# A change to a kernel

A Trainium2 kernel in raw Bass for eight cores. Each change is traced through the code before it is run; then its result is given, and at the end why.

## The inputs

From the reference program:

~~~python
kernel_name = 'mk_recurrent_d1_jaxref_4096_94b1a7'
def setup_inputs(seed: int = 0):
    np.random.seed(seed)
    _w = jnp.asarray
    def _L0_attn_setup():
        import jax, jax.numpy as jnp
        import numpy as np
        N_HEADS = 32
        N_KV_HEADS = 16
        N_EMBD = 4096
        HEAD_DIM = N_EMBD // N_HEADS
        GROUPS = N_HEADS // N_KV_HEADS
        KV_DIM = N_KV_HEADS * HEAD_DIM
        SCALE = 1.0 / np.sqrt(np.float32(N_HEADS))
        key = jax.random.key(seed)
        ks = jax.random.split(key, 4)
        B, T, C = (1, 2048, N_EMBD)
        s = 1.0 / np.sqrt(np.float32(C))
        return {'x': jax.random.normal(ks[0], (B, T, C), dtype=jnp.float32), 'Wq': jax.random.normal(ks[1], (C, C), dtype=jnp.float32) * s, 'bq': jnp.zeros((C,), dtype=jnp.float32), 'Wk': jax.random.normal(ks[2], (KV_DIM, C), dtype=jnp.float32) * s, 'bk': jnp.zeros((KV_DIM,), dtype=jnp.float32), 'Wv': jax.random.normal(ks[3], (KV_DIM, C), dtype=jnp.float32) * s, 'bv': jnp.zeros((KV_DIM,), dtype=jnp.float32)}
    _L0_attn_in = _L0_attn_setup()
    def _L0_ffn_setup():
        import jax, jax.numpy as jnp
        import numpy as np
        R = 16
        ALPHA = 32
        SCALING = ALPHA / R
        E = 8
        TOP_K = 2
        key = jax.random.key(seed)
        ks = jax.random.split(key, 5)
        B, S, D = (4, 2048, 4096)
        x = jax.random.normal(ks[0], (B, S, D), dtype=jnp.float32)
        base_W = jax.random.normal(ks[1], (D, D), dtype=jnp.float32) * 0.02
        router_W = jax.random.normal(ks[2], (E, D), dtype=jnp.float32) * 0.02
        lora_A = jax.random.normal(ks[3], (E, D, R), dtype=jnp.float32) * 0.02
        lora_B = jax.random.normal(ks[4], (E, R, D), dtype=jnp.float32) * 0.02
        return {'x': x, 'base_W': base_W, 'router_W': router_W, 'lora_A': lora_A, 'lora_B': lora_B}
    _L0_ffn_in = _L0_ffn_setup()
    _d = {
        "L0_attn_x": _L0_attn_in["x"],
        "L0_attn_Wq": _L0_attn_in["Wq"],
        "L0_attn_bq": _L0_attn_in["bq"],
        "L0_attn_Wk": _L0_attn_in["Wk"],
        "L0_attn_bk": _L0_attn_in["bk"],
        "L0_attn_Wv": _L0_attn_in["Wv"],
        "L0_attn_bv": _L0_attn_in["bv"],
        "L0_ffn_base_W": _L0_ffn_in["base_W"],
        "L0_ffn_router_W": _L0_ffn_in["router_W"],
        "L0_ffn_lora_A": _L0_ffn_in["lora_A"],
        "L0_ffn_lora_B": _L0_ffn_in["lora_B"],
    }
    _x0 = _d["L0_attn_x"]
    _d["L0_attn_x"] = jax.random.normal(jax.random.fold_in(jax.random.key(seed), 1), (4, 2048, 4096), dtype=_x0.dtype)
    del _x0
    return _d
~~~

## The kernel

This version passes the check below. Parts that the changes do not touch are left out, as marked.

~~~python
import numpy as np
import ml_dtypes
import concourse.bass as bass
import concourse.mybir as mybir
from concourse.bass_utils import run_bass_kernel_spmd
from contextlib import ExitStack
F32 = mybir.dt.float32
BF16 = mybir.dt.bfloat16
AF = mybir.ActivationFunctionType
ALU = mybir.AluOpType
AX = mybir.AxisListType
T = 2048
C = 4096
NCH = 32
NH = 8
SCALE = 1.0 / float(np.sqrt(np.float32(32)))
EPS = 1e-5
NEG = -1e30
G = 5
NHALF = NH * 48
NPT = 24
NPTT = 24
NT = 8
LAG = 8.0
LAST_LAG = 4.0
NF = NH * 16
NSTEP = NH * 32
def step_of(s):
    r = s % 32
    pair = r // 4
    return s // 32, pair if r % 2 else 15 - pair, (r // 2) % 2
def halves_of(s):
    i, qb, _ = step_of(s)
    r = s % 32
    first = 48 * i + r + (r + 1) // 2
    nk = 128 * (qb + 1)
    return [(first + h, k, min(nk, k + 1024)) for h, k in enumerate(range(0, nk, 1024))]
def step_of_half(n):
    r = n % 48
    return 32 * (n // 48) + (2 * (r // 3) + (1 if r % 3 == 2 else 0))
def max_no(s):
    return sum(3 if len(halves_of(r)) == 2 else 1 for r in range(s + 1))
def ring_places(blocks):
    place, older, pos, owner = [], [], 0, [None] * blocks
    for n in range(NHALF):
        _, k0, k1 = next(h for h in halves_of(step_of_half(n)) if h[0] == n)
        w = (k1 - k0) // 128
        if pos + w > blocks:
            pos = 0
        place.append(pos)
        older.append(sorted({o for o in owner[pos:pos + w] if o is not None}))
        owner[pos:pos + w] = [n] * w
        pos += w
    return place, older
def base_row(f):
    return f // 16, (15 - f % 16 // 2) if f % 2 == 0 else f % 16 // 2
def base_no(i, m):
    return 16 * i + (2 * (15 - m) if m >= 8 else 2 * m + 1)
def ts_order(i):
    return (0, 1, 2, 3) if i == 0 else (3, 0, 2, 1)
def kvq_no(tile):
    kind, i, ts = tile[0:3]
    at = ts_order(i).index(ts)
    if i == 0:
        return 4 * at + {"K": 0, "V": 1, "Q": 2}[kind] + (tile[3] if kind == "Q" else 0)
    if kind == "Q":
        return 16 * i + 8 + 4 * (at // 2) + 2 * tile[3] + at % 2
    return 16 * i + {"K": at, "V": 4 + at}[kind]
def v_no(i, ts):
    return 4 * i + ts_order(i).index(ts)
def build_order():
    kvq = []
    for p in range(1, NH):
        tiles = [("K", p, ts) for ts in ts_order(p)] + [("V", p, ts) for ts in ts_order(p)]
        tiles += [("Q", p, ts, j) for pair in ((3, 0), (2, 1)) for j in range(2) for ts in pair]
# ... lines 76 to 79 left out
        last = f >= NF - 16
        lead = 1 if last else (3 * p) // 7 + f % 2
        for k in range(2):
            at = max(0, 32 * (f // 16) + 4 * p + 2 * (f % 2) - lead + k * last)
            base_at.setdefault(at, []).append((("F",) + base_row(f), k))
    pt_older, ptt_older = ring_places(NPT)[1], ring_places(NPTT)[1]
    items, soon, late, put = [], [], [], set()
    clock, vector_free, scalar_free, exp_end = 0.0, 0.0, 0.0, {}
    def put_item(it):
        nonlocal clock
        if it[0] == "X" and it[2] == 0 and it[1] >= 4:
            put_needed(("O", it[1] - 4))
        items.append(it)
        put.add(it)
        if it[0] == "O":
            clock = max(clock, exp_end[halves_of(it[1])[-1][0]] + 3.0) + 0.06 * (step_of(it[1])[1] + 1)
        elif it[0] == "S":
            clock = max(clock, exp_end.get(halves_of(it[1])[it[2]][0] - 2, 0.0) + 0.2)
            clock += (halves_of(it[1])[it[2]][2] - halves_of(it[1])[it[2]][1]) / 2400.0
    def put_ready():
        soon.sort()
        while soon and soon[0][0] <= clock:
            put_item(soon.pop(0)[1])
    def put_needed(it):
        soon.sort()
        while it not in put:
            put_item(soon.pop([e[1][0] for e in soon].index(it[0]))[1])
    def put_piece(tile, k):
        nonlocal clock
        put_ready()
        if tile[0] == "F" and k == 0 and base_no(*tile[1:]) >= G:
            f = base_no(*tile[1:]) - G
            put_needed(("O", 32 * (f // 16) + 4 * (f % 16 // 2) + 2 + f % 2))
        put_item(("P", tile, k))
        clock += 1.75
        late[:] = [(c - 1, it) for c, it in late]
        while late and late[0][0] <= 0:
            put_item(late.pop(0)[1])
        if tile[0] == "V" and k == 3:
            late.append((1, ("VT", tile[1], tile[2])))
    def free_for(n):
        steps = [step_of_half(q) for m in (pt_older[n - 2] if n >= 2 else []) for q in ptt_older[m] + [m - NT]]
        for t in range(max(steps + [-1]) + 1):
            put_needed(("O", t))
        if n >= 2:
            t = step_of_half(n - 2)
            put_needed(("X", t, n - 2 - halves_of(t)[0][0]))
# ... lines 127 to 174 left out
    def begin(tile):
        b = last.index(min(last))
        bank[tile], prev[tile] = b, holder[b]
        last[b], holder[b] = 10 ** 6, tile
    def end(tile):
        ends[tile] = pieces - 1
        last[bank[tile]] = ends[tile]
    for ts in range(4):
        for tile in [("K", 0, ts), ("V", 0, ts), ("Q", 0, ts, 0), ("Q", 0, ts, 1)]:
# ... lines 184 to 187 left out
    for it in items:
# ... lines 189 to 195 left out
def build_program():
    nc = bass.Bass("TRN2", target_bir_lowering=False)
    xb = nc.dram_tensor("xb", [4, 128, NCH, 512], F32, kind="ExternalInput")
    wkqv = nc.dram_tensor("wkqv", [33, 128, 4096], F32, kind="ExternalInput")
    wf = nc.dram_tensor("wf", [NH, 128, 8192], F32, kind="ExternalInput")
    lBi = nc.dram_tensor("lBi", [NH, 128, 256], F32, kind="ExternalInput")
    rti = nc.dram_tensor("rti", [128, 256], F32, kind="ExternalInput")
    bqi = nc.dram_tensor("bqi", [128, 16], F32, kind="ExternalInput")
    bki = nc.dram_tensor("bki", [128, 8], F32, kind="ExternalInput")
    bvi = nc.dram_tensor("bvi", [128, 8], F32, kind="ExternalInput")
    idbi = nc.dram_tensor("idbi", [128, 128], BF16, kind="ExternalInput")
    idfi = nc.dram_tensor("idfi", [8, 8], F32, kind="ExternalInput")
    maski = nc.dram_tensor("maski", [128, 128], BF16, kind="ExternalInput")
    xsel = nc.dram_tensor("xsel", [NH, T, 256], F32, kind="ExternalInput")
    out = nc.dram_tensor("out", [NH, T, 256], F32, kind="ExternalOutput")
    ORDER = build_order()
    ENDS, BANK, PREV = count_order(ORDER)
    with ExitStack() as stack:
        en = stack.enter_context
        xn = en(nc.sbuf_tensor("xn", [128, 4, NCH, 512], BF16))
        wr = [en(nc.sbuf_tensor("wr%d" % r, [128, 4096], BF16)) for r in range(2)]
        wfs = en(nc.sbuf_tensor("wfs", [128, 8192], BF16))
        kT = [en(nc.sbuf_tensor("kT%d" % r, [128, T], BF16)) for r in range(2)]
        vt = [en(nc.sbuf_tensor("vt%d" % r, [128, T], BF16)) for r in range(2)]
        qT = [en(nc.sbuf_tensor("qT%d" % j, [128, T], BF16)) for j in range(2)]
        pp = en(nc.sbuf_tensor("pp", [128, 128 * (NPT + NPTT)], BF16))
        midgT = en(nc.sbuf_tensor("midgT", [128, T], BF16))
        gt = en(nc.sbuf_tensor("gt", [128, G * 256], F32))
        vT = en(nc.sbuf_tensor("vT", [128, 512], BF16))
        lB = en(nc.sbuf_tensor("lB", [128, 256], BF16))
        idb = en(nc.sbuf_tensor("idb", [128, 128], BF16))
        ones = en(nc.sbuf_tensor("ones", [128, 32], BF16))
        idf = en(nc.sbuf_tensor("idf", [8, 8], F32))
        maskn = en(nc.sbuf_tensor("maskn", [128, 128], BF16))
        bq = en(nc.sbuf_tensor("bq", [128, 16], F32))
        bk = en(nc.sbuf_tensor("bk", [128, 8], F32))
        bv = en(nc.sbuf_tensor("bv", [128, 8], F32))
        konst = en(nc.sbuf_tensor("konst", [128, 1], F32))
        negm = en(nc.sbuf_tensor("negm", [128, 12], F32))
        rsum = en(nc.sbuf_tensor("rsum", [128, 12], F32))
        rcp = en(nc.sbuf_tensor("rcp", [128, 4], F32))
        PT, PT_OLD = ring_places(NPT)
        PTT, PTT_OLD = ring_places(NPTT)
# ... lines 239 to 252 left out
        S = en(nc.psum_tensor("S", [128, 2048], F32))
        Ob = en(nc.psum_tensor("Ob", [128, 512], F32))
        pj = [en(nc.psum_tensor("pj%d" % b, [128, 512], F32)) for b in range(3)]
        Tb = pj[2]
        Tb16 = Tb.bitcast(BF16)
        sums, sqs = S[:, 1024:1536], S[:, 1536:2048]
        sem = {}
        for n in (["const_in", "cast_in", "konst_set", "sq_done", "sq_used", "p32_v", "p32_s", "mean_mm",
                   "ln_row", "ln_act", "xn_op", "lg_mm", "lg_ev", "gate_v", "gate_s", "mid_mm", "mid_done",
                   "pj_mm", "kvq_free", "s_mm", "masked", "max_done", "exp_done", "t_mm", "t_ev", "o_mm",
                   "sum_done", "rcp_done", "o_ev", "th_done", "g_done", "lb_in", "v_in"] + ["t_in%d" % n for n in range(NT)]
                  + ["xin%d" % n for n in range(16)]
                  + ["wr%d_in%d" % (r, k) for r in range(2) for k in range(4)]
                  + ["wf_in0", "wf_in1", "la_in0", "la_in1"]
                  + ["preset%d" % n for n in range(8)]
                  + ["out_st%d" % n for n in range(G)]):
            sem[n] = en(nc.semaphore(n))
        def ring_no(tile):
            kind, i = tile[0], tile[1]
            if i == 0:
                return {"K": 0, "V": 1}[kind]
            return {"K": 4 * i - 2, "V": 4 * i - 1, "Q": 4 * i + (tile[3] if kind == "Q" else 0)}[kind]
        def ring_chunks(k):
            return [8 * m + 2 * k + c for m in range(4) for c in range(2)]
        def av_ready(n):
            return sem["t_in%d" % (n % NT)], 16 * (n // NT + 1)
        def probs(n, k0, k1):
            return pp[:, 128 * PT[n]:128 * PT[n] + k1 - k0]
        def probs_t(n, k0, k1):
            return pp[:, 128 * (NPT + PTT[n]):128 * (NPT + PTT[n]) + k1 - k0]
        def block(ts):
            return slice(512 * ts, 512 * ts + 512)
        def tensor_program(E):
            def wait_bank(tile):
                old = PREV[tile]
                if old is not None and old[0] == "F":
                    E.wait_ge(sem["g_done"], base_no(old[1], old[2]) + 2)
                elif old is not None:
                    E.wait_ge(sem["kvq_free"], kvq_no(old) + 1)
            def proj_piece(tile, k):
                ts, dst = tile[2], pj[BANK[tile]]
                if tile[0] == "Q" and tile[1] == 0:
                    w, n = wfs[:, 4096 * tile[3]:4096 * (tile[3] + 1)], 0
                    insem = sem["wf_in%d" % tile[3]]
                else:
                    n = ring_no(tile) // 2
                    w, insem = wr[ring_no(tile) % 2], sem["wr%d_in%d" % (ring_no(tile) % 2, k)]
                E.wait_ge(insem, 16 * (n + 1))
                if k == 0:
                    wait_bank(tile)
                chunks = ring_chunks(k) if tile[1] > 0 else range(8 * k, 8 * k + 8)
                for no, ch in enumerate(chunks):
                    if tile == ("K", 0, ts) and ch % 4 == 0:
                        E.wait_ge(sem["xn_op"], 16 * ts + 2 * (ch // 4) + 2)
                    m = nc.tensor.matmul(dst[:, :], w[:, 128 * ch:128 * ch + 128], xn[:, ts, ch, :],
                                         start=(k == 0 and no == 0), stop=(k == 3 and no == 7))
                m.then_inc(sem["pj_mm"], 1)
            def base_piece(tile, k):
                _, i, tb = tile
                dst = pj[BANK[tile]][:, 0:256]
                E.wait_ge(sem["wf_in%d" % k], 16 + 64 * (i + 1))
                if k == 0:
                    wait_bank(tile)
                for ch in range(16 * k, 16 * k + 16):
                    m = nc.tensor.matmul(dst, xn[:, tb // 4, ch, 128 * (tb % 4):128 * (tb % 4) + 128], wfs[:, 256 * ch:256 * ch + 256],
                                     start=(ch == 0), stop=False)
                if k == 1:
                    E.wait_ge(sem["lb_in"], 16 * (i + 1))
                    if i == 0 and tb == 15:
                        E.wait_ge(sem["mid_done"], 4)
                    m = nc.tensor.matmul(dst, midgT[:, 128 * tb:128 * tb + 128], lB[:, :], start=False, stop=True)
                m.then_inc(sem["pj_mm"], 1)
            def statistics(ts, e):
                n = 8 * ts + e
# ... lines 327 to 337 left out
            def means(ts):
                E.wait_ge(sem["p32_v"], ts + 1)
                E.wait_ge(sem["p32_s"], ts + 1)
                nc.tensor.matmul(sums, mean, p32[0], start=True, stop=True)
                nc.tensor.matmul(sqs, mean, p32[1], start=True, stop=True).then_inc(sem["mean_mm"], 1)
            def low_rank(ts):
                if ts == 2:
                    E.wait_ge(sem["ln_row"], 6 * 3 + 3)
                for ch in range(NCH):
                    if ts == 0 and ch % 16 == 0:
                        E.wait_ge(sem["la_in%d" % (ch // 16)], 16)
                    w = lA[ch // 16][:, 128 * (ch % 16):128 * (ch % 16) + 128]
                    m = nc.tensor.matmul(S[:, block(ts)], w, xn[:, ts, ch, :], start=(ch == 0), stop=(ch == NCH - 1))
                m.then_inc(sem["mid_mm"], 1)
            E.wait_ge(sem["konst_set"], 3)
# ... lines 353 to 355 left out
            for ts in range(4):
                for n, tile in enumerate([("K", 0, ts), ("V", 0, ts)]):
# ... lines 358 to 361 left out
                    if tile == ("K", 0, 3):
                        E.wait_ge(sem["cast_in"], 16)
                        for ch in range(NCH):
                            for t4 in range(4):
                                m = nc.tensor.matmul(Ob[32 * t4:32 * t4 + 8, :], rt[:, 8 * ch:8 * ch + 8], xn[:, t4, ch, :],
                                                     start=(ch == 0), stop=(ch == NCH - 1))
                        m.then_inc(sem["lg_mm"], 1)
                if ts == 3:
                    E.wait_ge(sem["lg_ev"], 4)
                    E.wait_ge(sem["const_in"], 16 * 6)
                    for tc in range(16):
                        m = nc.tensor.transpose(Tb[:, 8 * tc:8 * tc + 8], lgT[:, 128 * tc:128 * tc + 128], idf[:, :])
                    m.then_inc(sem["t_mm"], 1)
                for k in range(4):
                    proj_piece(("Q", 0, ts, 0), k)
                    if k == 0 and ts < 3:
# ... lines 378 to 380 left out
                if ts == 3:
                    for r in range(2):
                        E.wait_ge(sem["gate_v"], 10)
                        E.wait_ge(sem["t_ev"], r + 1)
                        for b in range(8):
                            tc = 8 * r + b
                            m = nc.tensor.transpose(Tb16[:, 128 * b:128 * b + 128], wrep[:, 128 * tc:128 * tc + 128], idb[:, :])
                        m.then_inc(sem["t_mm"], 1)
                low_rank(ts)
            E.wait_ge(sem["t_ev"], 3)
            for it in ORDER:
                if it[0] == "P":
# ... lines 393 to 395 left out
                        proj_piece(it[1], it[2])
                elif it[0] == "S":
                    s, h = it[1], it[2]
                    i, qb, j = step_of(s)
                    n, k0, k1 = halves_of(s)[h]
                    if h == 0:
                        E.wait_ge(sem["kvq_free"], max(kvq_no(("K", i, t)) for t in range(qb // 4 + 1)) + 1)
                        E.wait_ge(sem["kvq_free"], kvq_no(("Q", i, qb // 4, j)) + 1)
                    if n < 2:
                        E.wait_ge(sem["mid_done"], 4)
                    else:
                        E.wait_ge(sem["exp_done"], n - 1)
                    slot = S[:, 1024 * (n % 2):1024 * (n % 2) + 1024]
                    for k in range(k0, k1, 512):
                        e = min(k1, k + 512)
                        m = nc.tensor.matmul(slot[:, k - k0:e - k0], qT[j][:, 128 * qb:128 * qb + 128],
                                             kT[i % 2][:, k:e], start=True, stop=True)
                    m.then_inc(sem["s_mm"], 1)
                elif it[0] == "O":
                    s = it[1]
                    i, qb, j = step_of(s)
                    E.wait_ge(sem["v_in"], 16 * max(v_no(i, t) + 1 for t in range(qb // 4 + 1)))
                    if s > 0:
                        E.wait_ge(sem["o_ev"], s)
                    for n, k0, k1 in halves_of(s):
                        E.wait_ge(*av_ready(n))
                        for k in range(k0, k1, 128):
                            m = nc.tensor.matmul(Ob[:, 0:128],
                                                 probs_t(n, k0, k1)[:, k - k0:k - k0 + 128], vt[i % 2][:, k:k + 128],
                                                 start=(k == 0), stop=(k == 128 * qb))
                    m.then_inc(sem["o_mm"], 1)
        def vector_program(E):
            nc.vector.memset(konst[:, :], EPS).then_inc(sem["konst_set"], 1)
            nc.vector.memset(ones[:, :], 1.0).then_inc(sem["konst_set"], 1)
            nc.vector.memset(mean, 1.0 / (32 * C)).then_inc(sem["konst_set"], 1)
            for ts in range(4):
                r0 = 6 * ts
                E.wait_ge(sem["sq_used"], 8 * ts + 8)
                nc.vector.tensor_copy(p32[0], sums).then_inc(sem["p32_v"], 1)
                E.wait_ge(sem["mean_mm"], ts + 1)
                nc.vector.tensor_copy(m32, sums).then_inc(sem["ln_row"], 1)
                E.wait_ge(sem["ln_row"], r0 + 1)
                nc.vector.tensor_mul(v32, m32, m32).then_inc(sem["ln_row"], 1)
                E.wait_ge(sem["ln_row"], r0 + 2)
                nc.vector.tensor_sub(v32, sqs, v32).then_inc(sem["ln_row"], 1)
                E.wait_ge(sem["ln_row"], r0 + 3)
                nc.vector.tensor_scalar(v32, v32, 0.0, None, ALU.max).then_inc(sem["ln_row"], 1)
                E.wait_ge(sem["ln_act"], 2 * ts + 2)
                nc.vector.tensor_copy(rb, r32).then_inc(sem["ln_row"], 1)
                nc.vector.scalar_tensor_tensor(mb, m32, -1.0, r32, ALU.mult, ALU.mult).then_inc(sem["ln_row"], 1)
                E.wait_ge(sem["ln_row"], r0 + 6)
                for q in range(8):
                    xq = xn[:, ts, 4 * q:4 * q + 4, :]
                    n = 16 * ts + 2 * q
                    nc.vector.tensor_mul(xq, xq, rb.unsqueeze(1).to_broadcast([128, 4, 512])).then_inc(sem["xn_op"], 1)
                    E.wait_ge(sem["xn_op"], n + 1)
                    nc.vector.tensor_add(xq, xq, mb.unsqueeze(1).to_broadcast([128, 4, 512])).then_inc(sem["xn_op"], 1)
                    if ts == 0 and q == 0:
                        E.wait_ge(sem["const_in"], 16 * 6)
                        nc.vector.tensor_scalar(bq[:, :], bq[:, :], SCALE, None, ALU.mult).then_inc(sem["konst_set"], 1)
                        nc.vector.tensor_scalar(bv[:, :], bv[:, :], 0.5, None, ALU.mult).then_inc(sem["konst_set"], 1)
            E.wait_ge(sem["lg_mm"], 1)
            for t4 in range(4):
                nc.vector.tensor_copy(lgT[:, block(t4)], Ob[32 * t4:32 * t4 + 8, :]).then_inc(sem["lg_ev"], 1)
            E.wait_ge(sem["t_mm"], 1)
            nc.vector.tensor_copy(lgn, Tb[:, 0:128]).then_inc(sem["t_ev"], 1)
            E.wait_ge(sem["t_ev"], 1)
            e8 = "p (c e) -> p c e"
            lgn3, l03, kp3, ex3 = (a.rearrange(e8, e=8) for a in (lgn, l0, kp, ex))
            nc.vector.tensor_reduce(m1, lgn3, AX.X, ALU.max).then_inc(sem["gate_v"], 1)
            E.wait_ge(sem["gate_v"], 1)
            nc.vector.tensor_sub(l03, lgn3, m1.unsqueeze(2).to_broadcast([128, 16, 8])).then_inc(sem["gate_v"], 1)
            E.wait_ge(sem["gate_v"], 2)
            nc.vector.tensor_scalar(kp, l0, 0.0, None, ALU.is_ge).then_inc(sem["gate_v"], 1)
            E.wait_ge(sem["gate_v"], 3)
            nc.vector.scalar_tensor_tensor(kp, kp, NEG, l0, ALU.mult, ALU.add).then_inc(sem["gate_v"], 1)
            E.wait_ge(sem["gate_v"], 4)
            nc.vector.tensor_reduce(m2, kp3, AX.X, ALU.max).then_inc(sem["gate_v"], 1)
# ... lines 474 to 481 left out
            nc.vector.tensor_mul(kp3, ex3, iv.unsqueeze(2).to_broadcast([128, 16, 8])).then_inc(sem["g_done"], 1)
            E.wait_ge(sem["g_done"], 1)
# ... lines 484 to 486 left out
                E.wait_ge(sem["t_mm"], r + 2)
                nc.vector.tensor_copy(wbig[:, 1024 * r:1024 * r + 1024], Tb16[:, :]).then_inc(sem["t_ev"], 1)
            E.wait_ge(sem["t_ev"], 3)
# ... lines 490 to 492 left out
            for it in ORDER:
                if it[0] == "S":
# ... lines 495 to 498 left out
                    c = 3 * (s % 4)
                    E.wait_ge(sem["s_mm"], n + 1)
                    if s >= 4 and h == 0:
                        E.wait_ge(sem["exp_done"], halves_of(s - 4)[-1][0] + 1)
                    if h == both:
                        diag = S[:, 1024 * (n % 2) + k1 - k0 - 128:1024 * (n % 2) + k1 - k0]
                        nc.vector.tensor_add(diag, diag, maskn[:, :]).then_inc(sem["masked"], 1)
                        E.wait_ge(sem["masked"], s + 1)
                    nc.vector.tensor_reduce(negm[:, c + h:c + h + 1], row, AX.X, ALU.max,
                                            negate=True).then_inc(sem["max_done"], 1)
                    if both and h == 1:
                        E.wait_ge(sem["max_done"], max_no(s) - 1)
                        nc.vector.tensor_tensor(negm[:, c + 2:c + 3], negm[:, c:c + 1], negm[:, c + 1:c + 2],
                                                ALU.min).then_inc(sem["max_done"], 1)
                elif it[0] == "P" and it[1][0] == "F" and it[2] == 1:
                    _, i, m = it[1]
                    f = base_no(i, m)
                    E.wait_ge(sem["th_done"], f + 1)
                    nc.vector.scalar_tensor_tensor(gslot[f % G], gslot[f % G], 1.0, pj[BANK[it[1]]][:, 0:256],
                                                   ALU.add, ALU.mult).then_inc(sem["g_done"], 1)
                elif it[0] == "O":
                    s = it[1]
                    i, qb, j = step_of(s)
                    f = base_no(i, qb)
                    c = 3 * (s % 4)
                    E.wait_ge(sem["exp_done"], halves_of(s)[-1][0] + 1)
                    if len(halves_of(s)) == 2:
                        nc.vector.tensor_add(rsum[:, c + 2:c + 3], rsum[:, c:c + 1],
                                             rsum[:, c + 1:c + 2]).then_inc(sem["sum_done"], 1)
                        E.wait_ge(sem["sum_done"], 16 * i + s % 32 // 2 + 1)
                        c += 2
                    nc.vector.reciprocal(rcp[:, s % 4:s % 4 + 1], rsum[:, c:c + 1]).then_inc(sem["rcp_done"], 1)
                    E.wait_ge(sem["rcp_done"], s + 1)
                    E.wait_ge(sem["o_mm"], s + 1)
                    E.wait_ge(sem["g_done"], f + 2)
                    gj = gslot[f % G][:, 128 * j:128 * j + 128]
                    nc.vector.scalar_tensor_tensor(gj, Ob[:, 0:128], rcp[:, s % 4:s % 4 + 1], gj,
                                                   ALU.mult, ALU.mult).then_inc(sem["o_ev"], 1)
        def scalar_program(E):
            def evict(tile):
                kind, i, ts = tile[0:3]
                src = pj[BANK[tile]]
                E.wait_ge(sem["pj_mm"], ENDS[tile] + 1)
                if kind == "K":
                    if i >= 2:
                        E.wait_ge(sem["s_mm"], 48 * (i - 1))
                    nc.scalar.activation(kT[i % 2][:, block(ts)], src[:, :], AF.Identity,
                                         bias=bk[:, i:i + 1]).then_inc(sem["kvq_free"], 1)
                elif kind == "V":
                    if v_no(i, ts) > 0:
                        E.wait_ge(sem["v_in"], 16 * v_no(i, ts))
                    nc.scalar.activation(vT[:, :], src[:, :], AF.Identity, bias=bv[:, i:i + 1],
                                         scale=0.5).then_inc(sem["kvq_free"], 1)
                else:
                    j = tile[3]
                    if i >= 1:
                        readers = [r for r in range(32 * (i - 1), 32 * i) if step_of(r)[1] // 4 == ts and step_of(r)[2] == j]
                        E.wait_ge(sem["s_mm"], halves_of(readers[-1])[-1][0] + 1)
                    n = 8 * j + i
                    nc.scalar.activation(qT[j][:, block(ts)], src[:, :], AF.Identity, bias=bq[:, n:n + 1],
                                         scale=SCALE).then_inc(sem["kvq_free"], 1)
            nc.scalar.preload_act_table_set("natural_log_exp_and_others")
            def squares(ts, e):
                n = 8 * ts + e
                E.wait_ge(sem["xin%d" % (n // 2)], 16)
                if n >= 2:
                    E.wait_ge(sem["sq_used"], n - 1)
                nc.scalar.activation(sqb[n % 2], xn[:, ts, 4 * e:4 * e + 4, :], AF.Square).then_inc(sem["sq_done"], 1)
            def partials(ts):
                E.wait_ge(sem["sq_used"], 8 * ts + 8)
                nc.scalar.activation(p32[1], sqs, AF.Identity).then_inc(sem["p32_s"], 1)
            def inverse_root(ts):
                E.wait_ge(sem["ln_row"], 6 * ts + 4)
                nc.scalar.activation(v32, v32, AF.Ln, bias=konst[:, 0:1]).then_inc(sem["ln_act"], 1)
                E.wait_ge(sem["ln_act"], 2 * ts + 1)
                nc.scalar.activation(r32, v32, AF.Exp, scale=-0.5).then_inc(sem["ln_act"], 1)
            for e in range(8):
                squares(0, e)
            E.wait_ge(sem["konst_set"], 3)
            partials(0)
            inverse_root(0)
            for ts in range(4):
                if ts < 3:
                    for e in range(5):
                        squares(ts + 1, e)
                else:
                    nc.scalar.preload_act_table_set("exp_and_others")
                if ts == 0:
                    E.wait_ge(sem["konst_set"], 5)
                evict(("K", 0, ts))
                if ts < 3:
                    for e in range(5, 8):
                        squares(ts + 1, e)
                    partials(ts + 1)
                evict(("V", 0, ts))
                if ts < 3:
                    inverse_root(ts + 1)
                else:
                    E.wait_ge(sem["gate_v"], 5)
                    nc.scalar.activation(ex, l0, AF.Exp).then_inc(sem["gate_s"], 1)
                    nc.scalar.activation(te, m2, AF.Exp).then_inc(sem["gate_s"], 1)
                evict(("Q", 0, ts, 0))
                evict(("Q", 0, ts, 1))
            def preset(f):
                i, m = base_row(f)
                rows = slice(128 * m, 128 * m + 128)
                E.dma_start(out[i, rows, :], xsel[i, rows, :]).then_inc(sem["preset%d" % (f % 8)], 16)
            preset(0)
            preset(1)
            for it in ORDER:
                if it[0] == "X":
# ... lines 610 to 612 left out
                    E.wait_ge(sem["max_done"], max_no(s))
# ... lines 614 to 616 left out
                        E.wait_ge(sem["o_ev"], s - 3)
                    top = c + 2 if len(halves_of(s)) == 2 else c
                    nc.scalar.activation(probs(n, k0, k1), S[:, 1024 * (n % 2):1024 * (n % 2) + k1 - k0], AF.Exp,
                                         bias=negm[:, top:top + 1], scale=1.0,
                                         accum_out=rsum[:, c + h:c + h + 1]).then_inc(sem["exp_done"], 1)
                elif it[0] == "P" and it[1][0] == "F":
                    if it[2] == 1:
                        _, i, m = it[1]
                        f = base_no(i, m)
                        E.wait_ge(sem["pj_mm"], ENDS[it[1]] + 1)
                        if f >= G:
                            E.wait_ge(sem["out_st%d" % (f % G)], 16 * (f // G))
                        nc.scalar.activation(gslot[f % G], pj[BANK[it[1]]][:, 0:256], AF.Tanh,
                                             scale=0.5).then_inc(sem["th_done"], 1)
                        if f + 2 < NF:
                            preset(f + 2)
                elif it[0] == "P" and it[2] == 3:
                    evict(it[1])
        def gpsimd_program(E):
            def load_ring(n, group, k):
                pairs = "p (m k c) -> p k m c"
                E.dma_start(wr[n % 2].rearrange(pairs, m=4, k=4)[:, k],
                            wkqv[group].rearrange(pairs, m=4, k=4)[:, k]).then_inc(sem["wr%d_in%d" % (n % 2, k)], 16)
            def load_first(n, group, k):
                E.dma_start(wr[n][:, 1024 * k:1024 * k + 1024],
                            wkqv[group, :, 1024 * k:1024 * k + 1024]).then_inc(sem["wr%d_in%d" % (n, k)], 16)
            def load_base(i, k):
                if k == 0:
                    E.dma_start(lB[:, :], lBi[i, :, :]).then_inc(sem["lb_in"], 16)
                each4 = "p (h m k c) -> p h k m c"
                E.dma_start(wfs.rearrange(each4, h=2, m=4, k=4)[:, k // 4, k % 4],
                            wf[i].rearrange(each4, h=2, m=4, k=4)[:, k // 4, k % 4]).then_inc(sem["wf_in%d" % (k // 4)], 16)
            def load_x(ts):
                for q in range(4):
                    E.dma_start(xn[:, ts, 8 * q:8 * q + 8, :],
                                xb[ts, :, 8 * q:8 * q + 8, :]).then_inc(sem["xin%d" % (4 * ts + q)], 16)
# ... lines 653 to 665 left out
            E.wait_ge(sem["pj_mm"], ENDS[("K", 0, 3)] + 1)
            for k in range(4):
                load_ring(2, 1, k)
            E.wait_ge(sem["pj_mm"], ENDS[("V", 0, 3)] + 1)
            for k in range(4):
                load_ring(3, 9, k)
            E.wait_ge(sem["pj_mm"], ENDS[("Q", 0, 3, 1)] + 1)
# ... lines 673 to 675 left out
            for it in ORDER:
                if it[0] == "P":
# ... lines 678 to 685 left out
                           ("Q", i, 1, 0): (4 * i + 2, i + 1), ("Q", i, 1, 1): (4 * i + 3, 9 + i)}.get(tile)
                    if k == 3 and nxt is not None and nxt[0] <= 4 * (NH - 1) + 1:
                        E.wait_ge(sem["pj_mm"], done)
                        ring_next += [(nxt[0], nxt[1], q) for q in range(4)]
                    if tile[0] == "F" and base_no(i, tile[2]) % 16 == 15 and k == 1 and i < NH - 1:
                        E.wait_ge(sem["pj_mm"], done)
                        base_next += [(i + 1, q) for q in range(8)]
                    if base_next:
                        E.wait_ge(sem["pj_mm"], done)
                        load_base(*base_next.pop(0))
                    if ring_next:
                        E.wait_ge(sem["pj_mm"], done)
                        load_ring(*ring_next.pop(0))
                elif it[0] == "O" and step_of(it[1])[2] == 1:
# ... lines 700 to 702 left out
                    E.wait_ge(sem["preset%d" % (f % 8)], 16 * (f // 8 + 1))
                    E.wait_ge(sem["o_ev"], s + 1)
                    E.dma_start(out[i, 128 * qb:128 * qb + 128, :], gslot[f % G],
                                accum_op=ALU.add).then_inc(sem["out_st%d" % (f % G)], 16)
            for n in range(G):
                E.wait_ge(sem["out_st%d" % n], 16 * len(range(n, NF, G)))
        def sync_program(E):
            for dst, src in [(idb, idbi), (maskn, maski), (idf, idfi), (bq, bqi), (bk, bki), (bv, bvi)]:
                E.dma_start(dst[:, :], src[:, :]).then_inc(sem["const_in"], 16)
            def transpose_v(i, ts):
                E.wait_ge(sem["kvq_free"], kvq_no(("V", i, ts)) + 1)
                if i >= 2:
                    E.wait_ge(sem["o_mm"], 32 * (i - 1))
                E.dma_start_transpose(vt[i % 2][:, block(ts)].rearrange("p (b d) -> p b d", d=128),
                                      vT[:, :]).then_inc(sem["v_in"], 16)
            for ts in range(4):
                transpose_v(0, ts)
            for it in ORDER:
                if it[0] == "VT":
                    transpose_v(it[1], it[2])
                elif it[0] == "X":
                    n, k0, k1 = halves_of(it[1])[it[2]]
                    E.wait_ge(sem["exp_done"], n + 1)
                    gone = [step_of_half(o) for o in PTT_OLD[n] + ([n - NT] if n >= NT else [])]
                    if gone:
                        E.wait_ge(sem["o_mm"], max(gone) + 1)
                    E.dma_start_transpose(probs_t(n, k0, k1).rearrange("p (b q) -> p b q", q=128),
                                          probs(n, k0, k1)).then_inc(av_ready(n)[0], 16)
        with nc.Block() as block_:
            @block_.tensor
            def _(E):
                tensor_program(E)
            @block_.vector
            def _(E):
                vector_program(E)
            @block_.scalar
            def _(E):
                scalar_program(E)
            @block_.gpsimd
            def _(E):
                gpsimd_program(E)
            @block_.sync
            def _(E):
                sync_program(E)
    return nc
def _head_cols(h):
    return [np.concatenate([np.arange(q * 128, (q + 1) * 128) for q in (8 * h + i, 16 + 8 * h + i)])
            for i in range(NH)]
def _group(w):
    n = w.shape[0]
    return w.T.reshape(NCH, 128, n).transpose(1, 0, 2).reshape(128, NCH * n)
def _host_prep(inputs):
# ... lines 755 to 762 left out
    idb = np.eye(128, dtype=ml_dtypes.bfloat16)
    idf = np.eye(8, dtype=np.float32)
# ... lines 765 to 770 left out
    for h in range(2):
        cols = _head_cols(h)
        kv = [np.arange(1024 * h + 128 * i, 1024 * h + 128 * i + 128) for i in range(NH)]
        qr = [c[128 * j:128 * j + 128] for j in range(2) for c in cols]
        groups = [Wk[r] for r in kv] + [Wv[r] for r in kv] + [Wq[r] for r in qr]
        halves.append(dict(
            wkqv=np.stack([_group(g) for g in groups] + [lAg]).astype(np.float32),
            wf=np.stack([_group(bW[c]) for c in cols]).astype(np.float32),
            lBi=np.stack([lBf[:, c] for c in cols]).astype(np.float32),
            bqi=np.ascontiguousarray(np.stack([bq[r] for r in qr], 1)).astype(np.float32),
            bki=np.ascontiguousarray(np.stack([bk[r] for r in kv], 1)).astype(np.float32),
            bvi=np.ascontiguousarray(np.stack([bv[r] for r in kv], 1)).astype(np.float32)))
    in_maps = []
    for c in range(8):
        b, h = c // 2, c % 2
        if h == 0:
            xb = np.ascontiguousarray(
                x[b].reshape(4, 512, NCH, 128).transpose(0, 3, 2, 1)).astype(np.float32)
# ... lines 789 to 792 left out
def kernel(**inputs):
    in_maps = _host_prep(inputs)
    nc = build_program()
    res = run_bass_kernel_spmd(nc, in_maps, core_ids=list(range(8)))
    outp = np.zeros((4, T, C), dtype=np.float32)
    for c in range(8):
        b = c // 2
        o = np.asarray(res.results[c]["out"], dtype=np.float32)
        for i, cols in enumerate(_head_cols(c % 2)):
            outp[b][:, cols] = o[i]
    return outp
~~~

## The check

Each version is built for the chip and then run in the instruction-level simulator with its race detector on. The run must end, and the outputs must be finite and agree with the reference within bounds. A version can fail by a data race, a semaphore race, a deadlock, NaN or inf, wrong values, a read of memory that it has not written, or a refusal by the build. The simulator fills memory that was never written with NaN and refuses most reads of bytes that still belong to an earlier tile.

## Change 1, to the kernel above

~~~diff
--- before.py
+++ after.py
@@ -58,14 +58,14 @@
     return 16 * i + (2 * (15 - m) if m >= 8 else 2 * m + 1)
 def ts_order(i):
     return (0, 1, 2, 3) if i == 0 else (3, 0, 2, 1)
-def kvq_no(tile):
+def kq_no(tile):
     kind, i, ts = tile[0:3]
     at = ts_order(i).index(ts)
     if i == 0:
-        return 4 * at + {"K": 0, "V": 1, "Q": 2}[kind] + (tile[3] if kind == "Q" else 0)
+        return 3 * at + (1 + tile[3] if kind == "Q" else 0)
     if kind == "Q":
-        return 16 * i + 8 + 4 * (at // 2) + 2 * tile[3] + at % 2
-    return 16 * i + {"K": at, "V": 4 + at}[kind]
+        return 12 * i + 4 + 4 * (at // 2) + 2 * tile[3] + at % 2
+    return 12 * i + at
 def v_no(i, ts):
     return 4 * i + ts_order(i).index(ts)
 def build_order():
@@ -83,7 +83,7 @@
             at = max(0, 32 * (f // 16) + 4 * p + 2 * (f % 2) - lead + k * last)
             base_at.setdefault(at, []).append((("F",) + base_row(f), k))
     pt_older, ptt_older = ring_places(NPT)[1], ring_places(NPTT)[1]
-    items, soon, late, put = [], [], [], set()
+    items, soon, put = [], [], set()
     clock, vector_free, scalar_free, exp_end = 0.0, 0.0, 0.0, {}
     def put_item(it):
         nonlocal clock
@@ -112,11 +112,6 @@
             put_needed(("O", 32 * (f // 16) + 4 * (f % 16 // 2) + 2 + f % 2))
         put_item(("P", tile, k))
         clock += 1.75
-        late[:] = [(c - 1, it) for c, it in late]
-        while late and late[0][0] <= 0:
-            put_item(late.pop(0)[1])
-        if tile[0] == "V" and k == 3:
-            late.append((1, ("VT", tile[1], tile[2])))
     def free_for(n):
         steps = [step_of_half(q) for m in (pt_older[n - 2] if n >= 2 else []) for q in ptt_older[m] + [m - NT]]
         for t in range(max(steps + [-1]) + 1):
@@ -202,7 +197,7 @@
     rti = nc.dram_tensor("rti", [128, 256], F32, kind="ExternalInput")
     bqi = nc.dram_tensor("bqi", [128, 16], F32, kind="ExternalInput")
     bki = nc.dram_tensor("bki", [128, 8], F32, kind="ExternalInput")
-    bvi = nc.dram_tensor("bvi", [128, 8], F32, kind="ExternalInput")
+    bvi = nc.dram_tensor("bvi", [NH, 128, 128], F32, kind="ExternalInput")
     idbi = nc.dram_tensor("idbi", [128, 128], BF16, kind="ExternalInput")
     idfi = nc.dram_tensor("idfi", [8, 8], F32, kind="ExternalInput")
     maski = nc.dram_tensor("maski", [128, 128], BF16, kind="ExternalInput")
@@ -221,7 +216,7 @@
         pp = en(nc.sbuf_tensor("pp", [128, 128 * (NPT + NPTT)], BF16))
         midgT = en(nc.sbuf_tensor("midgT", [128, T], BF16))
         gt = en(nc.sbuf_tensor("gt", [128, G * 256], F32))
-        vT = en(nc.sbuf_tensor("vT", [128, 512], BF16))
+        bv = en(nc.sbuf_tensor("bv", [128, 256], F32))
         lB = en(nc.sbuf_tensor("lB", [128, 256], BF16))
         idb = en(nc.sbuf_tensor("idb", [128, 128], BF16))
         ones = en(nc.sbuf_tensor("ones", [128, 32], BF16))
@@ -229,7 +224,6 @@
         maskn = en(nc.sbuf_tensor("maskn", [128, 128], BF16))
         bq = en(nc.sbuf_tensor("bq", [128, 16], F32))
         bk = en(nc.sbuf_tensor("bk", [128, 8], F32))
-        bv = en(nc.sbuf_tensor("bv", [128, 8], F32))
         konst = en(nc.sbuf_tensor("konst", [128, 1], F32))
         negm = en(nc.sbuf_tensor("negm", [128, 12], F32))
         rsum = en(nc.sbuf_tensor("rsum", [128, 12], F32))
@@ -259,8 +253,8 @@
         sem = {}
         for n in (["const_in", "cast_in", "konst_set", "sq_done", "sq_used", "p32_v", "p32_s", "mean_mm",
                    "ln_row", "ln_act", "xn_op", "lg_mm", "lg_ev", "gate_v", "gate_s", "mid_mm", "mid_done",
-                   "pj_mm", "kvq_free", "s_mm", "masked", "max_done", "exp_done", "t_mm", "t_ev", "o_mm",
-                   "sum_done", "rcp_done", "o_ev", "th_done", "g_done", "lb_in", "v_in"] + ["t_in%d" % n for n in range(NT)]
+                   "pj_mm", "kq_free", "v_done", "bv_in0", "bv_in1", "bv_half", "s_mm", "masked", "max_done", "exp_done", "t_mm", "t_ev", "o_mm",
+                   "sum_done", "rcp_done", "o_ev", "th_done", "g_done", "lb_in"] + ["t_in%d" % n for n in range(NT)]
                   + ["xin%d" % n for n in range(16)]
                   + ["wr%d_in%d" % (r, k) for r in range(2) for k in range(4)]
                   + ["wf_in0", "wf_in1", "la_in0", "la_in1"]
@@ -287,8 +281,10 @@
                 old = PREV[tile]
                 if old is not None and old[0] == "F":
                     E.wait_ge(sem["g_done"], base_no(old[1], old[2]) + 2)
+                elif old is not None and old[0] == "V":
+                    E.wait_ge(sem["v_done"], v_no(old[1], old[2]) + 1)
                 elif old is not None:
-                    E.wait_ge(sem["kvq_free"], kvq_no(old) + 1)
+                    E.wait_ge(sem["kq_free"], kq_no(old) + 1)
             def proj_piece(tile, k):
                 ts, dst = tile[2], pj[BANK[tile]]
                 if tile[0] == "Q" and tile[1] == 0:
@@ -304,8 +300,13 @@
                 for no, ch in enumerate(chunks):
                     if tile == ("K", 0, ts) and ch % 4 == 0:
                         E.wait_ge(sem["xn_op"], 16 * ts + 2 * (ch // 4) + 2)
-                    m = nc.tensor.matmul(dst[:, :], w[:, 128 * ch:128 * ch + 128], xn[:, ts, ch, :],
-                                         start=(k == 0 and no == 0), stop=(k == 3 and no == 7))
+                    if tile[0] == "V":
+                        for t in range(0, 512, 128):
+                            m = nc.tensor.matmul(dst[:, t:t + 128], xn[:, ts, ch, t:t + 128], w[:, 128 * ch:128 * ch + 128],
+                                                 start=(k == 0 and no == 0 and t == 0), stop=(k == 3 and no == 7 and t == 384))
+                    else:
+                        m = nc.tensor.matmul(dst[:, :], w[:, 128 * ch:128 * ch + 128], xn[:, ts, ch, :],
+                                             start=(k == 0 and no == 0), stop=(k == 3 and no == 7))
                 m.then_inc(sem["pj_mm"], 1)
             def base_piece(tile, k):
                 _, i, tb = tile
@@ -368,7 +369,7 @@
                         m.then_inc(sem["lg_mm"], 1)
                 if ts == 3:
                     E.wait_ge(sem["lg_ev"], 4)
-                    E.wait_ge(sem["const_in"], 16 * 6)
+                    E.wait_ge(sem["const_in"], 16 * 5)
                     for tc in range(16):
                         m = nc.tensor.transpose(Tb[:, 8 * tc:8 * tc + 8], lgT[:, 128 * tc:128 * tc + 128], idf[:, :])
                     m.then_inc(sem["t_mm"], 1)
@@ -399,8 +400,8 @@
                     i, qb, j = step_of(s)
                     n, k0, k1 = halves_of(s)[h]
                     if h == 0:
-                        E.wait_ge(sem["kvq_free"], max(kvq_no(("K", i, t)) for t in range(qb // 4 + 1)) + 1)
-                        E.wait_ge(sem["kvq_free"], kvq_no(("Q", i, qb // 4, j)) + 1)
+                        E.wait_ge(sem["kq_free"], max(kq_no(("K", i, t)) for t in range(qb // 4 + 1)) + 1)
+                        E.wait_ge(sem["kq_free"], kq_no(("Q", i, qb // 4, j)) + 1)
                     if n < 2:
                         E.wait_ge(sem["mid_done"], 4)
                     else:
@@ -414,7 +415,7 @@
                 elif it[0] == "O":
                     s = it[1]
                     i, qb, j = step_of(s)
-                    E.wait_ge(sem["v_in"], 16 * max(v_no(i, t) + 1 for t in range(qb // 4 + 1)))
+                    E.wait_ge(sem["v_done"], max(v_no(i, t) + 1 for t in range(qb // 4 + 1)))
                     if s > 0:
                         E.wait_ge(sem["o_ev"], s)
                     for n, k0, k1 in halves_of(s):
@@ -425,11 +426,27 @@
                                                  start=(k == 0), stop=(k == 128 * qb))
                     m.then_inc(sem["o_mm"], 1)
         def vector_program(E):
+            def halve_bias(i):
+                E.wait_ge(sem["bv_in%d" % (i % 2)], 16 * (i // 2 + 1))
+                b = bv[:, 128 * (i % 2):128 * (i % 2) + 128]
+                nc.vector.tensor_scalar(b, b, 0.5, None, ALU.mult).then_inc(sem["bv_half"], 1)
+            def evict_v(i, ts):
+                E.wait_ge(sem["pj_mm"], ENDS[("V", i, ts)] + 1)
+                E.wait_ge(sem["bv_half"], i + 1)
+                if i >= 2:
+                    E.wait_ge(sem["o_mm"], 32 * (i - 1))
+                d = "p (t d) -> p t d"
+                b = bv[:, 128 * (i % 2):128 * (i % 2) + 128].unsqueeze(1).to_broadcast([128, 4, 128])
+                nc.vector.scalar_tensor_tensor(vt[i % 2][:, block(ts)].rearrange(d, d=128),
+                                               pj[BANK[("V", i, ts)]].rearrange(d, d=128), 0.5, b,
+                                               ALU.mult, ALU.add).then_inc(sem["v_done"], 1)
             nc.vector.memset(konst[:, :], EPS).then_inc(sem["konst_set"], 1)
             nc.vector.memset(ones[:, :], 1.0).then_inc(sem["konst_set"], 1)
             nc.vector.memset(mean, 1.0 / (32 * C)).then_inc(sem["konst_set"], 1)
             for ts in range(4):
                 r0 = 6 * ts
+                if ts > 0:
+                    evict_v(0, ts - 1)
                 E.wait_ge(sem["sq_used"], 8 * ts + 8)
                 nc.vector.tensor_copy(p32[0], sums).then_inc(sem["p32_v"], 1)
                 E.wait_ge(sem["mean_mm"], ts + 1)
@@ -451,9 +468,11 @@
                     E.wait_ge(sem["xn_op"], n + 1)
                     nc.vector.tensor_add(xq, xq, mb.unsqueeze(1).to_broadcast([128, 4, 512])).then_inc(sem["xn_op"], 1)
                     if ts == 0 and q == 0:
-                        E.wait_ge(sem["const_in"], 16 * 6)
+                        E.wait_ge(sem["const_in"], 16 * 5)
                         nc.vector.tensor_scalar(bq[:, :], bq[:, :], SCALE, None, ALU.mult).then_inc(sem["konst_set"], 1)
-                        nc.vector.tensor_scalar(bv[:, :], bv[:, :], 0.5, None, ALU.mult).then_inc(sem["konst_set"], 1)
+                if ts == 0:
+                    halve_bias(0)
+            evict_v(0, 3)
             E.wait_ge(sem["lg_mm"], 1)
             for t4 in range(4):
                 nc.vector.tensor_copy(lgT[:, block(t4)], Ob[32 * t4:32 * t4 + 8, :]).then_inc(sem["lg_ev"], 1)
@@ -510,6 +529,10 @@
                         E.wait_ge(sem["max_done"], max_no(s) - 1)
                         nc.vector.tensor_tensor(negm[:, c + 2:c + 3], negm[:, c:c + 1], negm[:, c + 1:c + 2],
                                                 ALU.min).then_inc(sem["max_done"], 1)
+                elif it[0] == "P" and it[1][0] == "K" and it[2] == 3 and it[1][2] == ts_order(it[1][1])[3]:
+                    halve_bias(it[1][1])
+                elif it[0] == "P" and it[1][0] == "V" and it[2] == 3:
+                    evict_v(it[1][1], it[1][2])
                 elif it[0] == "P" and it[1][0] == "F" and it[2] == 1:
                     _, i, m = it[1]
                     f = base_no(i, m)
@@ -543,12 +566,7 @@
                     if i >= 2:
                         E.wait_ge(sem["s_mm"], 48 * (i - 1))
                     nc.scalar.activation(kT[i % 2][:, block(ts)], src[:, :], AF.Identity,
-                                         bias=bk[:, i:i + 1]).then_inc(sem["kvq_free"], 1)
-                elif kind == "V":
-                    if v_no(i, ts) > 0:
-                        E.wait_ge(sem["v_in"], 16 * v_no(i, ts))
-                    nc.scalar.activation(vT[:, :], src[:, :], AF.Identity, bias=bv[:, i:i + 1],
-                                         scale=0.5).then_inc(sem["kvq_free"], 1)
+                                         bias=bk[:, i:i + 1]).then_inc(sem["kq_free"], 1)
                 else:
                     j = tile[3]
                     if i >= 1:
@@ -556,7 +574,7 @@
                         E.wait_ge(sem["s_mm"], halves_of(readers[-1])[-1][0] + 1)
                     n = 8 * j + i
                     nc.scalar.activation(qT[j][:, block(ts)], src[:, :], AF.Identity, bias=bq[:, n:n + 1],
-                                         scale=SCALE).then_inc(sem["kvq_free"], 1)
+                                         scale=SCALE).then_inc(sem["kq_free"], 1)
             nc.scalar.preload_act_table_set("natural_log_exp_and_others")
             def squares(ts, e):
                 n = 8 * ts + e
@@ -584,13 +602,12 @@
                 else:
                     nc.scalar.preload_act_table_set("exp_and_others")
                 if ts == 0:
-                    E.wait_ge(sem["konst_set"], 5)
+                    E.wait_ge(sem["konst_set"], 4)
                 evict(("K", 0, ts))
                 if ts < 3:
                     for e in range(5, 8):
                         squares(ts + 1, e)
                     partials(ts + 1)
-                evict(("V", 0, ts))
                 if ts < 3:
                     inverse_root(ts + 1)
                 else:
@@ -630,7 +647,7 @@
                                              scale=0.5).then_inc(sem["th_done"], 1)
                         if f + 2 < NF:
                             preset(f + 2)
-                elif it[0] == "P" and it[2] == 3:
+                elif it[0] == "P" and it[1][0] != "V" and it[2] == 3:
                     evict(it[1])
         def gpsimd_program(E):
             def load_ring(n, group, k):
@@ -707,19 +724,16 @@
             for n in range(G):
                 E.wait_ge(sem["out_st%d" % n], 16 * len(range(n, NF, G)))
         def sync_program(E):
-            for dst, src in [(idb, idbi), (maskn, maski), (idf, idfi), (bq, bqi), (bk, bki), (bv, bvi)]:
+            for dst, src in [(idb, idbi), (maskn, maski), (idf, idfi), (bq, bqi), (bk, bki)]:
                 E.dma_start(dst[:, :], src[:, :]).then_inc(sem["const_in"], 16)
-            def transpose_v(i, ts):
-                E.wait_ge(sem["kvq_free"], kvq_no(("V", i, ts)) + 1)
+            def load_bias(i):
                 if i >= 2:
-                    E.wait_ge(sem["o_mm"], 32 * (i - 1))
-                E.dma_start_transpose(vt[i % 2][:, block(ts)].rearrange("p (b d) -> p b d", d=128),
-                                      vT[:, :]).then_inc(sem["v_in"], 16)
-            for ts in range(4):
-                transpose_v(0, ts)
+                    E.wait_ge(sem["v_done"], 4 * (i - 1))
+                E.dma_start(bv[:, 128 * (i % 2):128 * (i % 2) + 128], bvi[i, :, :]).then_inc(sem["bv_in%d" % (i % 2)], 16)
+            load_bias(0)
             for it in ORDER:
-                if it[0] == "VT":
-                    transpose_v(it[1], it[2])
+                if it[0] == "P" and it[1][0] == "K" and it[2] == 0 and it[1][2] == ts_order(it[1][1])[0]:
+                    load_bias(it[1][1])
                 elif it[0] == "X":
                     n, k0, k1 = halves_of(it[1])[it[2]]
                     E.wait_ge(sem["exp_done"], n + 1)
@@ -779,7 +793,8 @@
             lBi=np.stack([lBf[:, c] for c in cols]).astype(np.float32),
             bqi=np.ascontiguousarray(np.stack([bq[r] for r in qr], 1)).astype(np.float32),
             bki=np.ascontiguousarray(np.stack([bk[r] for r in kv], 1)).astype(np.float32),
-            bvi=np.ascontiguousarray(np.stack([bv[r] for r in kv], 1)).astype(np.float32)))
+            bvi=np.ascontiguousarray(np.broadcast_to(np.stack([bv[r] for r in kv])[:, None, :],
+                                                     (NH, 128, 128))).astype(np.float32)))
     in_maps = []
     for c in range(8):
         b, h = c // 2, c % 2
~~~

### Trace

1. Hunks in order.
- `kvq_no` becomes `kq_no`, numbering only K and Q evictions (12 per head).
- `build_order` loses `late` and the `VT` items.
- `bvi` becomes [8,128,128]. `vT` [128,512] BF16 goes, and `bv` grows to [128,256] F32 in two halves.
- Semaphores: `kvq_free` and `v_in` go; `kq_free`, `v_done`, `bv_in0`, `bv_in1` and `bv_half` come.
- `wait_bank` gains a V case. V's `proj_piece` swaps its operands into four column ranges of one bank.
- `const_in` totals drop from 6 to 5, and `konst_set` from 5 to 4.
- S and O waits are renamed. Vector gains `halve_bias` and `evict_v`; Scalar loses V; Sync swaps `transpose_v` for `load_bias`. The host broadcasts `bvi`.

2. Numbering. Scalar evicts K, Q0, Q1 per ts for head 0: `3 * at` gives 0, 3, 6, 9 for K, and Q gives 1, 2, 4, 5 and so on to 11. Head 1: K at 0..3 gives 12..15. Q runs over pairs (3,0),(2,1), with j outside ts: 16, 17 (j=0), 18, 19 (j=1), then 20..23. Head 7 ends at 84+4+4+2+1 = 95. Scalar's ORDER walk evicts K then Q in this order, with V skipped by `it[1][0] != "V"`. `v_no` counts 0..31 in Vector's own order. One engine increments each counter, so thresholds are cumulative.

3. V matmul values. `xn[:, ts, ch, t:t + 128]` is stationary [128 channels, 128 tokens]; `w[:, 128 * ch:...]` is moving [128 channels, 128 dims]. The product is tokens by dims, stored at columns t..t+127. That is the layout the old transpose gave `vt`, and O reads `vt[i % 2][:, k:k + 128]` as keys by dims. Head 0 uses chunks 8k..8k+7; later heads use `ring_chunks(k)`; both cover 32 chunks over four pieces.

4. Does `start` on only t=0 spoil the other three ranges? At k=0, no=0, t=0 it clears the bits of the whole 2 KiB bank over all four quadrants. At t=128, 256 and 384 the bits are clear, so each overwrites and sets its columns; from no=1 all four accumulate. The Trainium skill's PSUM page names this idiom for disjoint columns (`first_mm` only on the first matmul issued in the bank). No second start follows within the tile. `stop` sits on the last matmul only, and that page gives it no observable effect. Sums are right.

5. Eviction values. `evict_v` computes 0.5·psum + b, with b already halved: the old 0.5·V + 0.5·bias. The host rows are `bv[r]` repeated on 128 partitions, with dims along the free axis, matching the new layout; `unsqueeze(1).to_broadcast([128, 4, 128])` repeats them per token block. Operands: one PSUM input, one SBUF input, both starting at partition 0, output BF16 in SBUF. Shapes are [128,4,128] throughout. Legal.

6. The `bv` halves. Sync loads i=0 before ORDER and i=1..7 at the first K piece. `load_bias(2)` waits `v_done` 4, so head 0's four evictions have finished reading half 0; `load_bias(7)` waits 24, covering heads 0..5. `bv_in0` counts 16, 32, 48, 64 for i=0, 2, 4, 6, and `halve_bias` waits `16 * (i // 2 + 1)`. Could two loads on one semaphore overlap? The next same-parity load needs evictions that waited `bv_half`, hence the prior load's full count. No. The in-place halving is guarded from its readers by `bv_half >= i + 1`.

7. Constants. Five DMAs raise `const_in` to 80, and both printed waits ask 80. Three memsets plus the `bq` scaling make `konst_set` 4, as Scalar now asks. Head 0's bias is halved after the ts=0 loop, before `evict_v(0, 0)`.

8. Can Vector block in the prologue? At ts=1 it runs `evict_v(0, 0)` before producing `p32_v` 2. If Tensor ran `means(1)` before V(0,0) finished, both would stop. V's loop body and the body under `if k == 0 and ts < 3:` in Q are partly left out, so the place of `means` is not printed. Scalar's printed order fits statistics riding on K and V with means afterwards: five squares, K, three squares, `partials`. The printed lines show no cycle. At ts=3 the logits matmuls precede V(0,3), `evict_v(0, 3)` precedes Vector's `lg_mm` wait, and Tensor needs `lg_ev` only after V(0,3). Scalar's `gate_v` wait comes before the Q evictions; the first transposes feeding that gate precede Q(0,3,0), so no loop closes.

9. Bank reuse. A tile replacing V in a bank waits `v_done >= v_no + 1`; K or Q waits `kq_free`. The old counter also implied preceding evictions of other banks; does a reuse need that? Each bank has its own `PREV`, so each reuse waits for its own holder. Exact banks rest on `count_order`, partly left out, and unaltered in how it assigns them. In the prologue the next holder may need `v_done`, which Vector provides at the next ts, or at once after ts=3, without needing that holder.

10. Writing `vt`. `evict_v(2, 3)` overwrites `vt[0]` after `o_mm >= 32`, so all head-0 steps have finished reading; head 7 asks 192, heads 0..5. The risk moved to Vector: if O(30) lay after that V item in ORDER, Vector would block, since O matmuls wait on `o_ev`. Head p has 64 pieces against 32 steps of head p-1. V starts after 16 K pieces, so its first tile ends at piece 20, no earlier than about step 10 at an even spread. `put_item` forces O(s-4) before X(s), and `free_for` forces X two halves back before S(n). By about step 10 the previous head's last O lies several steps behind. The spreading lines are partly left out, but the printed margins cover it.

11. Other ORDER waits. `halve_bias` sits at K's last piece; Sync loads at K's first piece, after only earlier X items, whose `exp_done` sources also come earlier. `evict_v` follows its own tile's pieces, and O waits for V tiles projected in the preceding head. These waits point backwards.

12. Leftovers. Removed: the `vT` reuse wait, together with its buffer; `v_in`, replaced for O by `v_done`; and `VT`, whose printed consumer went with it. Aliases in the lines after `PTT_OLD` are left out. Space falls: -1024 -32 +1024 bytes per partition.

13. Weighing. No fault follows from the printed lines. The riskiest new access is Vector's write of `vt[i % 2]` while older O matmuls may still read it; `E.wait_ge(sem["o_mm"], 32 * (i - 1))` closes it. The remaining doubt is a hang through the unseen placement of means or V pieces. The forecast is a pass.

Verdict before the run: it passes the check (chance of passing: 85 in 100).

### Result

The version passed the check. It also gave the right result on a Trainium2 chip.

## Why change 1 passed

A near version failed with a semaphore race:

~~~text
SemaphoreRace: DVE (I-17911) waits for semaphore $120 bv_in >= 16, which can be met by SP (I-25215) (incremented it to 16) and also by SP (I-25216) (incremented it to 32): on hardware the wait may pass after either.
~~~

From that version to this one:

~~~diff
--- before.py
+++ after.py
@@ -254,5 +254,5 @@
         for n in (["const_in", "cast_in", "konst_set", "sq_done", "sq_used", "p32_v", "p32_s", "mean_mm",
                    "ln_row", "ln_act", "xn_op", "lg_mm", "lg_ev", "gate_v", "gate_s", "mid_mm", "mid_done",
-                   "pj_mm", "kq_free", "v_done", "bv_in", "bv_half", "s_mm", "masked", "max_done", "exp_done", "t_mm", "t_ev", "o_mm",
+                   "pj_mm", "kq_free", "v_done", "bv_in0", "bv_in1", "bv_half", "s_mm", "masked", "max_done", "exp_done", "t_mm", "t_ev", "o_mm",
                    "sum_done", "rcp_done", "o_ev", "th_done", "g_done", "lb_in"] + ["t_in%d" % n for n in range(NT)]
                   + ["xin%d" % n for n in range(16)]
@@ -304,5 +304,5 @@
                         for t in range(0, 512, 128):
                             m = nc.tensor.matmul(dst[:, t:t + 128], xn[:, ts, ch, t:t + 128], w[:, 128 * ch:128 * ch + 128],
-                                                 start=(k == 0 and no == 0), stop=(k == 3 and no == 7))
+                                                 start=(k == 0 and no == 0 and t == 0), stop=(k == 3 and no == 7 and t == 384))
                     else:
                         m = nc.tensor.matmul(dst[:, :], w[:, 128 * ch:128 * ch + 128], xn[:, ts, ch, :],
@@ -428,5 +428,5 @@
         def vector_program(E):
             def halve_bias(i):
-                E.wait_ge(sem["bv_in"], 16 * (i + 1))
+                E.wait_ge(sem["bv_in%d" % (i % 2)], 16 * (i // 2 + 1))
                 b = bv[:, 128 * (i % 2):128 * (i % 2) + 128]
                 nc.vector.tensor_scalar(b, b, 0.5, None, ALU.mult).then_inc(sem["bv_half"], 1)
@@ -730,5 +730,5 @@
                 if i >= 2:
                     E.wait_ge(sem["v_done"], 4 * (i - 1))
-                E.dma_start(bv[:, 128 * (i % 2):128 * (i % 2) + 128], bvi[i, :, :]).then_inc(sem["bv_in"], 16)
+                E.dma_start(bv[:, 128 * (i % 2):128 * (i % 2) + 128], bvi[i, :, :]).then_inc(sem["bv_in%d" % (i % 2)], 16)
             load_bias(0)
             for it in ORDER:
~~~

The place where the near version was caught is the bias double buffer. `load_bias(1)` skips the `v_done` wait, which starts at `if i >= 2`, so it can be in flight together with `load_bias(0)`.

The near version counted both on one `bv_in`. Its message says DVE's wait for 16 can be met by SP I-25215 or by I-25216; only `load_bias` increments `bv_in`, so the increments to 16 and to 32 are those two loads. The DMA page gives the rule: when two DMAs in flight share a semaphore, early engine completions of the later one can fill the earlier one's count. `halve_bias(0)` could then run before its half had landed.

The passing version uses `sem["bv_in%d" % (i % 2)]` and waits `16 * (i // 2 + 1)`. The next load of the same parity waits `v_done` at `4 * (i - 1)`. Those evictions waited `bv_half`, which in turn waited for the earlier load's full count, so loads on one semaphore never overlap.

The other differing line is `start=(k == 0 and no == 0 and t == 0)`. By the PSUM page each start clears the bits of the whole bank. In the near version the start at t=384 would leave the first three ranges' bits clear, so their second chunk would overwrite the first. That outcome is not run: the message names only the semaphore. The chip run covers the passing version alone.

The trace in hindsight. The forecast was right. Steps 4 and 6 decided it: step 4 closed the bank-wide clear, and step 6 closed the overlap of two loads on one semaphore. Both are places where the near version differs.

The recount agrees: `kq_no` ends at 95, head p has 16 + 16 + 32 = 64 pieces, `load_bias(7)` waits 24, and space changes by -32 bytes per partition.

Steps 8, 9 and 10 rested partly on left-out lines: where `means` sits, how banks are assigned and how pieces are spread. The pass settles the doubt of a hang for this order. Step 13 ranked the `vt` write as the riskiest, while the near run shows that the bias semaphore was an actual trap.

To carry over. When a change adds a double-buffered DMA load whose first two loads have no wait between them, check that each slot has its own semaphore. When one matmul is split into column ranges of one PSUM bank whose accumulation groups are open at once, check that no matmul but the first range's first carries `start`.
